# A change to a kernel

A Trainium2 kernel in raw Bass. Each change is traced through the code before it is run; then its result is given, and at the end why.

## The inputs

From the reference program:

~~~python
kernel_name = 'mk_adj_seq_d1_adj_128_027991'
_drawn_inputs = setup_inputs
def setup_inputs(seed: int = 0):
    np.random.seed(seed)
    _w = jnp.asarray
    def _rec_inputs():
        import jax
        import jax.numpy as jnp
        _gk = jax.random.key(seed)
        x = -0.003407 + 1.001 * jax.random.normal(jax.random.fold_in(_gk, 1), (3327, 128), jnp.float32)
        _a = jax.random.bernoulli(jax.random.fold_in(_gk, 2), 0.00120228, (3327, 3327))
        adj = _a.astype(jnp.int32)
        return x, adj
    x, adj = _rec_inputs()
    def _L0_gnn_setup():
        import jax, jax.numpy as jnp
        import numpy as np
        LAYER_IDX = 2
        T = 5
        K = 2
        EXP_DILATION = False
        QUANTILES = (0.25, 0.5, 0.75)
        SELF_RATIO = 0.5
        USE_SELF = True
        RESIDUAL = True
        key = jax.random.key(seed)
        kx, ka, kw = jax.random.split(key, 3)
        N, D = (1024, 128)
        x = jax.random.normal(kx, (N, D), dtype=jnp.float32)
        A = (jax.random.uniform(ka, (N, N)) < 0.05).astype(jnp.int32)
        W = jax.random.normal(kw, (D, D), dtype=jnp.float32) / np.sqrt(D).astype(np.float32)
        b = jnp.zeros((D,), dtype=jnp.float32)
        return {'x': x, 'A': A, 'W': W, 'b': b}
    _L0_gnn_all = _L0_gnn_setup()
    _L0_gnn_in = {k: v for k, v in _L0_gnn_all.items() if k in ('W', 'b', )}
    del _L0_gnn_all
    return {
        "x": x,
        "adj": adj,
        "L0_gnn_W": _L0_gnn_in["W"],
        "L0_gnn_b": _L0_gnn_in["b"],
    }
def setup_inputs(seed=0):
    import zlib
    import numpy as np
    out = dict(_drawn_inputs(seed))
    spreads = {'L0_gnn_b': (0.0, 0.1)}
    factors = {}
    for name, (base, spread) in spreads.items():
        noise = np.random.default_rng([zlib.crc32(name.encode()), seed]).standard_normal(out[name].shape)
        drawn = base * np.exp(spread * noise) if base else spread * noise
        out[name] = jnp.asarray(drawn.astype(out[name].dtype))
    for name, factor in factors.items():
        out[name] = (out[name] * factor).astype(out[name].dtype)
    return out
~~~

## The kernel

This version passes the check below. Parts that the changes do not touch are left out, as marked.

~~~python
from contextlib import ExitStack
import concourse.bass as bass
import numpy as np
from concourse import mybir
F32 = mybir.dt.float32
BF16 = mybir.dt.bfloat16
I32 = mybir.dt.int32
U32 = mybir.dt.uint32
ALU = mybir.AluOpType
ACT = mybir.ActivationFunctionType
AX = mybir.AxisListType
P = 128
D = 128
NT = 26
NP = NT * P
BLOCKS = ((0, 3), (3, 6), (6, 9), (9, 12), (12, 15), (15, 18), (18, 22), (22, 26))
COUNT_FIRST = (7, 12, 14, 18, 19)
NB = len(BLOCKS)
PAIRS = 3
ALONE = 2 * PAIRS
LAST = NB - 1
# ... lines 22 to 27 left out
SW = NP // STRIPS
HW = SW // 2
QW = SW // 4
QSTEP = 256
ID_BITS = 10
KEYS = 8
MID = 16
# ... lines 35 to 37 left out
NDUMMY = NB * P + MID
ROWS = DUMMY + NDUMMY
# ... lines 40 to 46 stand in the diff
def block_of(t):
    return next(b for b, (first, end) in enumerate(BLOCKS) if first <= t < end)
# ... lines 49 to 52 left out
def build(nc, N, x_table, xT_in, adj, wT_in, b, flag_rows, out):
    with ExitStack() as ctx:
        def sb(name, shape, dt):
            return ctx.enter_context(nc.sbuf_tensor(name, shape, dt))
        def psum(name, shape, dt=F32):
            return ctx.enter_context(nc.psum_tensor(name, shape, dt))
        def sem(name):
            return ctx.enter_context(nc.semaphore(name))
# ... lines 61 to 64 left out
        w_pool = sb("w_pool", [P, D], F32)
# ... lines 66 to 70 left out
        ident = sb("ident", [P, P], F32)
        ones_bf = sb("ones_bf", [P, P], BF16)
        ones_f = sb("ones_f", [P, P], F32)
        before, whole = [sb("before", [P, P], BF16)[:]], [sb("whole", [P, P], BF16)[:]]
# ... lines 75 to 83 left out
        dummy_row = sb("dummy_row", [P, NB + 1], F32)
# ... lines 85 to 115 left out
        bound_s = [sb(f"bound_s{i}", [P, 2], F32) for i in range(2)]
# ... lines 117 to 125 left out
        gath_s = [sb(f"gath_s{i}", [P, KEYS, D], F32) for i in range(2)]
# ... lines 127 to 130 left out
        pick = sb("pick", [P, 3, D], F32)
        a_low, a_sum = order[:, 0:4, :], pick[:, 0:2, :]
        agg = sb("agg", [P, NB, D], F32)
        spots = [sb(f"spots{i}", [P, 3 * P], F32) for i in range(2)]
        comb = [sb(f"comb{i}", [P, WIDE * P], F32) for i in range(2)]
        y_sb = sb("y_sb", [P, D], F32)
        res = [sb(f"res{i}", [P, WIDE, D], F32) for i in range(2)]
        mrec = sb("mrec", [MID, 35], F32)
        mwords = sb("mwords", [MID, 32], I32)
# ... lines 140 to 144 left out
        mtop = sb("mtop", [MID, MID], F32)
        mgone = sb("mgone", [MID, 3], F32)
# ... lines 147 to 165 stand in the diff
        bad = sb("bad", [P, NB + 2 * NT], F32)
        bad_t = sb("bad_t", [P, 2, NB], F32)
        places = sb("places", [P, NT, 2], F32)
        negative = sb("negative", [P, 2 * NT], F32)
        slow_sum = sb("slow_sum", [P, 1], F32)
        slow_n = sb("slow_n", [P, 1], I32)
# ... lines 172 to 184 left out
        late_spots = free[:, 0:4 * WIDE * P].rearrange("p (b r) -> p b r", b=4)
        mval = free[:, 4 * WIDE * P:5 * WIDE * P].rearrange("p (g m s) -> p g m s", g=2, m=MID)
# ... lines 187 to 189 left out
        msort = quads_a[:, 0, 0:2, :].rearrange("p g (m s) -> p g m s", s=8)
# ... lines 191 to 198 left out
        def late_at(b):
            return late_pairs[:, b - 2, :] if b < 4 else late_spots[:, b - 4, 0:rows_of(b)]
        ps_w = [[psum(f"ps_w{i}{h}", [P, 512]) for h in range(2)] for i in range(2)]
        ps_place = psum("ps_place", [P, 512])
        ps_out = [psum(f"ps_out{i}", [P, 512]) for i in range(2)]
        ps_comb = psum("ps_comb", [P, 512])
        ps_class = [bank[:, 0:NT].rearrange("p (t c) -> p t c", c=2) for bank in (ps_place, ps_out[1])]
        ps_mid = ps_w[0][0][:, 0:NB]
        ps_mT = ps_w[0][0][:, 256:512]
# ... lines 208 to 216 stand in the diff
        s_step = sem("vector_step")
        s_bzero = sem("bias_rows_cleared")
# ... lines 219 to 224 left out
        s_kept = sem("places_kept")
        s_class = sem("rows_classed")
        s_place = sem("places_counted")
        s_hot = sem("hot_ready")
        s_w = sem("words_filled")
        s_wread = sem("words_read")
        s_ismid = sem("mid_flags_ready")
        s_midsum = sem("mid_flags_summed")
# ... lines 233 to 238 stand in the diff
        s_rows = sem("rows_of_slots_ready")
        s_spots = sem("spots_ready")
        s_near = sem("distances_ready")
        s_spots_late = sem("late_spots_ready")
        s_pads = sem("pads_written")
        s_gath_a = sem("rows_a_gathered")
        s_gath_b = [sem(f"rows_b_gathered{i}") for i in range(2)]
        s_gath_s = [sem(f"rows_alone_gathered{i}") for i in range(2)]
# ... lines 247 to 259 stand in the diff
        s_scat = sem("mid_rows_added")
        s_mkeys = sem("mid_keys_ready")
        s_mspread = sem("mid_keys_spread")
        s_mdiag = sem("mid_weights_ready")
        s_mwide = sem("mid_weights_spread")
        s_mrow = sem("mid_rows_ready")
# ... lines 266 to 268 left out
        s_slps = sem("slow_count_in_psum")
# ... lines 270 to 273 left out
        s_mval = sem("mid_values_ready")
        s_magg = sem("mid_agg_ready")
        s_myps = sem("mid_y_in_psum")
        s_my = sem("mid_y_ready")
        s_slsum = sem("slow_summed")
        s_sln = sem("slow_count_ready")
# ... lines 280 to 290 left out
        def _(sp):
            def load(t):
                if t >= RING:
                    sp.wait_ge(s_sq, t - RING + 1)
                if t >= IN_FLIGHT:
                    u = t - IN_FLIGHT
                    sp.wait_ge(s_adj[u % RING], 16 * (u // RING + 1))
                sp.dma_start(adj_ring[t % RING][:], adj[t * P:(t + 1) * P, :]).then_inc(s_adj[t % RING], 16)
            def write_out(u):
                first, end = BLOCKS[u]
                sp.wait_ge(s_res, u + 1)
                sp.dma_start(out[first * P:end * P, :].rearrange("(t p) d -> p t d", p=P),
                             res[u % 2][:, 0:end - first, :]).then_inc(s_out[u], 16)
            for t in range(NT):
                load(t)
            sp.dma_start(xT[:, 0:EARLY * P], xT_in[:, 0:EARLY * P]).then_inc(s_xT, 16)
            sp.dma_start(xT[:, EARLY * P:NP], xT_in[:, EARLY * P:NP]).then_inc(s_xT_late, 16)
# ... lines 308 to 315 stand in the diff
                    sp.wait_ge(s_res, LAST + 1)
                else:
# ... lines 318 to 323 stand in the diff
                sp.wait_ge(s_out[LAST], 32)
                sp.wait_ge(s_scat, 16)
                sp.dma_start(flag_rows[0:NP].rearrange("(t p) -> p t", p=P), over_i[:],
                             allow_slow_non_contiguous=True).then_inc(s_slsc, 16)
                sp.wait_ge(s_slbad, 16 * (NB + 1))
                sp.dma_start(slow_row, flag_rows[0:N].rearrange("(a n) -> a n", a=1)).then_inc(s_slin, 16)
                sp.wait_ge(s_slin, 16)
                with sp.Fori(0, N) as r:
                    is_slow = sp.value_load(slow_row[0:1, bass.ds(r, 1)], min_val=0, max_val=1)
                    with sp.If(is_slow > 0):
                        sp.dma_start(a_row[:, 0:N], adj[bass.ds(r, 1), 0:N].broadcast_to([P, N])).then_inc(s_ra, 16)
                        sp.wait_ge(s_ro, 1)
                        sp.sem_clear(s_ro)
                        sp.dma_start(out[bass.ds(r, 1), :].rearrange("a d -> d a"), out_col[:],
                                     allow_slow_non_contiguous=True).then_inc(s_rw, 16)
                        sp.wait_ge(s_rw, 16)
                        sp.sem_clear(s_rw)
            for u in range(LAST):
                sp.wait_ge(s_out[u], 16)
            sp.wait_ge(s_out[LAST], 32)
            sp.wait_ge(s_scat, 16)
        @block.gpsimd
        def _(pool):
            steps = [0]
            def step(ins):
                steps[0] += 1
                ins.then_inc(s_pool_step, 1)
                pool.wait_ge(s_pool_step, steps[0])
# ... lines 352 to 380 left out
            numbers(meta[:, :, 1], [[P, NT]], 0, 0)
            step(numbers(meta[:, :, 2], [[0, NT]], 0, 1))
            nc.gpsimd.sem_inc(s_const, 1)
            step(nc.gpsimd.memset(ident[:], 0.0))
# ... lines 385 to 390 stand in the diff
            numbers(row_nos[:], [[1, WIDE * P]], 1, 0)
            numbers(row_base[:, 0:ALONE + 1], [[3 * P, ALONE + 1]], -1, 0)
            nc.gpsimd.memset(row_base[:, LAST:NB], float(BLOCKS[LAST][0] * P - 1))
            numbers(dummy_row[:], [[P, NB + 1]], DUMMY, 1)
# ... lines 395 to 404 left out
            nc.gpsimd.sem_inc(s_const, 1)
# ... lines 406 to 425 left out
            gather_alone(1)
            pool.wait_ge(s_midx, 1)
# ... lines 428 to 435 stand in the diff
            pool.wait_ge(s_my, 1)
# ... lines 437 to 442 stand in the diff
                flags = flag_rows.rearrange("(r a) -> r a", a=1)
                for c in range(NB + 1):
# ... lines 445 to 450 left out
        def _(act):
# ... lines 452 to 466 left out
            def write_pads(j):
                act.wait_ge(s_first, j - 1)
                nc.scalar.activation(gath_b[j % 2][:, KEYS - 2:KEYS, :], pads[:], ACT.Copy).then_inc(s_pads, 1)
            def comb_copy(b):
                n = rows_of(b)
                act.wait_ge(s_combps, b + 1)
                if b >= 2:
                    act.wait_ge(s_outps, b - 1)
                nc.scalar.activation(comb[b % 2][:, 0:n], ps_comb[:, 0:n], ACT.Copy).then_inc(s_comb, 1)
            def out_copy(b):
# ... lines 477 to 480 left out
                nc.scalar.activation(res[b % 2][:, 0:n, :], ps_out[b % 2][:, 0:n * D].rearrange("p (t d) -> p t d", d=D),
                                     ACT.Copy).then_inc(s_res, 1)
            def find_spots(b):
                at = late_at(b)
                act.wait_ge(s_rows, b // 2 + 1 if b < ALONE else b - PAIRS + 1)
                nc.scalar.activation(at, row_nos[:, 0:rows_of(b)], ACT.Square, bias=row_use[:, b:b + 1],
                                     scale=-1.0).then_inc(s_near, 1)
                act.wait_ge(s_near, b - 1)
                nc.scalar.activation(at, at, ACT.Relu, bias=ones_f[:, 0:1], scale=-1.0).then_inc(s_spots_late, 1)
# ... lines 490 to 494 left out
            for t in range(NT):
# ... lines 496 to 499 left out
                if t == 8:
                    act.wait_ge(s_vconst, 1)
                    for u in range(2):
                        last = nc.scalar.activation(mgath[:, u, :], mid_pads[:], ACT.Copy)
                    last.then_inc(s_mpads, 1)
# ... lines 505 to 509 left out
            find_spots(2)
            find_spots(3)
# ... lines 512 to 520 stand in the diff
            find_spots(7)
            out_copy(3)
# ... lines 523 to 527 left out
            nc.scalar.activation(mspots[:], row_nos[0:MID, :], ACT.Square, bias=mlast[:, 2:3],
                                 scale=-1.0).then_inc(s_mnear, 1)
            act.wait_ge(s_mnear, 1)
            nc.scalar.activation(mspots[:], mspots[:], ACT.Relu, bias=ones_f[0:MID, 0:1],
                                 scale=-1.0).then_inc(s_mspots, 1)
# ... lines 533 to 535 left out
            for sign in range(2):
                for u in range(2):
                    last = nc.scalar.activation(
                        mval[:, sign, :, u * 8:u * 8 + 8],
                        ps_mT[:, u * P:(u + 1) * P].rearrange("p (m s) -> p m s", s=8), ACT.Copy,
                        scale=-1.0 if sign else 1.0)
            last.then_inc(s_mval, 1)
# ... lines 543 to 551 stand in the diff
                                 ACT.Copy).then_inc(s_res, 1)
        @block.tensor
        def _(pe):
            def count_places(t):
                pe.wait_ge(s_class, t + 1)
                b = block_of(t)
                first = BLOCKS[b][0]
                at = place_of(t)
                nc.tensor.matmul(at, level_row, level[:, t, :], start=True, stop=False, skip_group_check=True)
                for u in range(first, t + 1):
                    up = before if u == t else whole
                    if b < ALONE:
                        six = b % 2
                        nc.tensor.matmul(at, up[0], classes[:, u, :], start=False, stop=False, skip_group_check=True)
                        last = nc.tensor.matmul(at[:, six:six + 1], up[1], classes[:, u, 1 - six:2 - six],
                                                start=False, stop=(u == t), skip_group_check=True)
                    else:
                        last = nc.tensor.matmul(at[:, 0:1], up[0], classes[:, u, 0:1], start=False, stop=(u == t),
                                                skip_group_check=True)
                last.then_inc(s_place, 1)
            def number_words(b):
                if b >= 2:
                    pe.wait_ge(s_wread, b - 1)
                for h in range(2):
                    part = slice(h * HW, (h + 1) * HW)
                    nc.tensor.matmul(ps_w[b % 2][h][:, 0:HW], unit_rows[:], word_no[:, part],
                                     start=True, stop=False, skip_group_check=True)
            def fill_words(t):
                b = block_of(t)
                end = t == last_tile(b)
                pe.wait_ge(s_hot, t + 1)
                for s in range(STRIPS):
                    for h in range(2):
                        first = s * SW + h * HW
                        last = nc.tensor.matmul(ps_w[b % 2][h][:, 0:HW], hot[t % 3][:, s, :],
# ... lines 587 to 591 left out
                last.then_inc(s_w, 1)
            def count_mid():
                pe.wait_ge(s_midsum, 1)
                nc.tensor.matmul(ps_mid, before[0], is_mid[:], start=True, stop=False, skip_group_check=True)
                nc.tensor.matmul(ps_mid[:, 1:NB], whole[0], mid_sum[:, 0:NB - 1], start=False, stop=True,
                                 skip_group_check=True).then_inc(s_mplace, 1)
            def collect_mid():
                pe.wait_ge(s_mhot, 1)
                for b in range(NB):
# ... lines 601 to 611 stand in the diff
                else:
                    pe.wait_ge(s_spots_late, b - 1)
                    at = late_at(b)
                if b >= 1:
                    pe.wait_ge(s_comb, b)
                nc.tensor.matmul(ps_comb[:, 0:rows_of(b)], agg[:, b, :], at, start=True, stop=True).then_inc(s_combps, 1)
            def own_part(b):
                first, end = BLOCKS[b]
# ... lines 620 to 626 left out
                if b == 1:
                    pe.wait_ge(s_kept, 1)
                if b >= 2:
                    pe.wait_ge(s_res, b - 1)
                bank = ps_out[b % 2]
# ... lines 632 to 637 left out
            def listed_part(b):
                first, end = BLOCKS[b]
                pe.wait_ge(s_comb, b + 1)
                for t in range(end - first):
                    last = nc.tensor.matmul(ps_out[b % 2][:, t * D:(t + 1) * D], comb[b % 2][:, t * P:(t + 1) * P],
                                            w_pool[:], start=False, stop=True, skip_group_check=True)
                last.then_inc(s_outps, 1)
            last_first, last_end = BLOCKS[LAST]
            def last_bank(t):
                return ps_out[1 - t // 2][:, t % 2 * D:t % 2 * D + D]
            def own_part_last():
                pe.wait_ge(s_res, LAST)
                for h in range(2):
                    nc.tensor.matmul(ps_out[1 - h][:, 0:2 * D], ones_bf[0:3 * SPACE, :],
                                     b_parts[:, 0:2, :].rearrange("p t d -> p (t d)"), start=True, stop=False,
                                     skip_group_check=True)
                for t in range(WIDE):
                    nc.tensor.matmul(last_bank(t), xT[:, (last_first + t) * P:(last_first + t + 1) * P], w_dense[:],
                                     start=False, stop=False, skip_group_check=True)
# ... lines 657 to 671 stand in the diff
                    pe.wait_ge(s_my, 1)
                for t in range(2 * h, 2 * h + 2):
# ... lines 674 to 683 stand in the diff
            pe.wait_ge(s_const, 1)
            count_places(0)
            for t in range(NT):
                if t + 1 < NT and t in COUNT_FIRST:
# ... lines 688 to 712 left out
            turn(5)
            pe.wait_ge(s_mkeys, 1)
# ... lines 715 to 742 stand in the diff
                pe.wait_ge(s_slin, 16)
                with pe.Fori(0, N) as r:
                    is_slow = pe.value_load(slow_row[0:1, bass.ds(r, 1)], min_val=0, max_val=1)
                    with pe.If(is_slow > 0):
                        pe.wait_ge(s_rc, 1)
                        pe.sem_clear(s_rc)
                        nc.tensor.matmul(ps_comb[:, 0:1], wT[:], comb_col[:], start=True, stop=True).then_inc(s_rp, 1)
        @block.vector
        def _(dve):
            v = nc.vector
            steps = [0]
            def did(ins):
                steps[0] += 1
                ins.then_inc(s_step, 1)
                return steps[0]
            def need(n):
                dve.wait_ge(s_step, n)
            def step(ins):
                need(did(ins))
# ... lines 762 to 770 left out
            def prepare():
# ... lines 772 to 791 left out
                dve.sem_inc(s_vconst, 1)
            def place_rows(t):
# ... lines 794 to 805 left out
                last.then_inc(s_hot, 1)
            def list_words(b):
# ... lines 808 to 813 left out
                dve.sem_inc(s_wread, 1)
            def find_keys(blocks):
# ... lines 816 to 820 left out
                v.tensor_scalar(is_mid[:, first:end], n, 11.0, 2.0, ALU.is_ge, ALU.mult).then_inc(s_ismid, 1)
# ... lines 822 to 862 left out
            def list_pair(j):
# ... lines 864 to 869 left out
                dve.sem_inc(s_idx_a, 1)
# ... lines 871 to 874 left out
                dve.sem_inc(s_idx_b, 1)
# ... lines 876 to 881 left out
                dve.sem_inc(s_rows, 1)
            def list_alone(i):
# ... lines 884 to 895 left out
                dve.sem_inc(s_rows, 1)
# ... lines 897 to 899 left out
            def place_mid():
                dve.wait_ge(s_mplace, 1)
                v.tensor_tensor(hot_mid[:], slot_code[:, 0:MID].unsqueeze(1).broadcast_to([P, NB, MID]),
                                ps_mid.unsqueeze(2).broadcast_to([P, NB, MID]), ALU.is_equal).then_inc(s_mhot, 1)
                did(v.tensor_scalar(bad_t[:, 1, :], ps_mid, float(MID - OUT_OF_CLASS), None, ALU.is_lt))
            def low_high(dst_lo, dst_hi, a, c):
                if dst_lo is not None:
                    last = v.tensor_tensor(dst_lo, a, c, ALU.min)
                if dst_hi is not None:
                    last = v.tensor_tensor(dst_hi, a, c, ALU.max)
                did(last)
            def layer_done():
                need(steps[0])
            def pool_a(j):
# ... lines 914 to 921 left out
                dve.sem_inc(s_agg_a, 1)
# ... lines 923 to 931 left out
            def merge_quads():
                A, B, S = quads_a, quads_b, merged
# ... lines 934 to 940 left out
            def merge_middle():
                S = merged
                low_high(S[:, 4:6, :], S[:, 6:8, :], S[:, 10:12, :], S[:, 0:2, :])
                layer_done()
            def pool_b_ends():
                S, T = merged, order
                v.tensor_tensor(T[:, 3, :], S[:, 3, :], S[:, 4, :], ALU.max)
                step(v.tensor_tensor(T[:, 0:3, :], S[:, 3:8:2, :], S[:, 4:9:2, :], ALU.min))
            def pool_b_picks(j):
                T = order
# ... lines 951 to 953 left out
                v.tensor_tensor(agg[hi, 2 * j, :], pick[hi, 0, :], pick[hi, 1, :], ALU.add)
                step(v.tensor_tensor(agg[lo, 2 * j + 1, :], pick[lo, 0, :], pick[lo, 1, :], ALU.add))
                dve.sem_inc(s_agg_b, 1)
            def gathered_b(j):
# ... lines 958 to 970 stand in the diff
                v.tensor_copy(res[LAST % 2][:, 2:4, :],
                              ps_out[0][:, 0:2 * D].rearrange("p (t d) -> p t d", d=D)).then_inc(s_res_late, 1)
            for t in range(NT):
# ... lines 974 to 995 left out
                if t == 12:
                    gathered_b(0)
                    sort_pairs(gath_b[0])
                    dve.sem_inc(s_first, 1)
# ... lines 1000 to 1008 left out
                if t == 19:
                    gathered_b(1)
                    sort_pairs(gath_b[1])
                    dve.sem_inc(s_first, 1)
# ... lines 1013 to 1022 left out
                if t == 23:
                    pool_a(2)
                    gathered_b(2)
                    sort_pairs(gath_b[0])
                    dve.sem_inc(s_first, 1)
# ... lines 1028 to 1036 stand in the diff
            list_alone(1)
            place_mid()
            pool_b_picks(2)
            S, T = merged, order
            gath = gath_s[0]
            pg = gath[:].rearrange("p (a c) d -> p a c d", c=2)
            pb = quads_b[:].rearrange("p q (h c) d -> p (q h) c d", c=2)
            qa = quads_a[:].rearrange("p q (h c) d -> p q h (c d)", h=2)
            qb = quads_b[:].rearrange("p q (h c) d -> p q h (c d)", h=2)
            n = mrec[:, 0:1]
# ... lines 1047 to 1059 stand in the diff
            need(g1)
            g2 = did(v.scalar_tensor_tensor(out=mgone[:, 1:2], in0=n, scalar=14.0, in1=mgone[:, 0:1], op0=ALU.is_ge,
                                            op1=ALU.add))
# ... lines 1063 to 1073 left out
            A, B = quads_a, quads_b
# ... lines 1075 to 1102 left out
            dve.sem_inc(s_mkeys, 1)
            counted = did(v.tensor_reduce(mcount[:], mfound[:], AX.X, ALU.add))
            need(both)
            did(v.tensor_tensor(T[:, 3:5, :], S[:, 3:6:2, :], S[:, 4:7:2, :], ALU.max))
# ... lines 1107 to 1150 stand in the diff
            bad_rows = bad[:, NB:].rearrange("p (t c) -> p t c", c=2)
            signs = negative[:].rearrange("p (t c) -> p t c", c=2)
            did(v.tensor_scalar(negative[:], places[:].rearrange("p t c -> p (t c)"), 0.0, None, ALU.is_lt))
            did(v.scalar_tensor_tensor(out=bad_t[:, 0, :], in0=counts, scalar=6.0, in1=valid[:], op0=ALU.is_ge,
# ... lines 1155 to 1159 left out
            v.scalar_tensor_tensor(out=bad_rows[:, first_alone:NT, :], in0=alone_rows,
                                   scalar=float(P - OUT_OF_CLASS), in1=signs[:, first_alone:NT, :],
                                   op0=ALU.is_ge, op1=ALU.mult)
            did(v.tensor_tensor(bad[:, 0:NB], bad_t[:, 0, :], bad_t[:, 1, :], ALU.subtract))
# ... lines 1164 to 1209 stand in the diff
                restart()
                step(v.tensor_copy(flag_t[:], dummy_row[:]))
                step(v.tensor_tensor(flag_t[:, 0:NB], rec[:, :, 1], rec[:, :, 2], ALU.add))
                step(v.tensor_tensor(flag_t[:, 0:NB], flag_t[:, 0:NB], dummy_row[:, 0:NB], ALU.subtract))
# ... lines 1214 to 1280 left out
    N = x.shape[0]
# ... lines 1282 to 1299 left out
    N = x.shape[0]
# ... lines 1301 to 1310 left out
~~~

## The check

Each version is built for the chip and then run in the instruction-level simulator with its race detector on. The run must end, and the outputs must be finite and agree with the reference within bounds. A version can fail by a data race, a semaphore race, a deadlock, NaN or inf, wrong values, a read of memory that it has not written, or a refusal by the build. The simulator fills memory that was never written with NaN and refuses most reads of bytes that still belong to an earlier tile.

## Change 1, to the kernel above

~~~diff
--- before.py
+++ after.py
@@ -40,7 +40,7 @@
 BIG = float(np.finfo(np.float32).max)
 THIRD_HALF = float(np.float32(0.5) * np.float32(1.0 / 3.0))
 UNIT = float(1 << ID_BITS)
-WARM = 24
+WARM = 12
 WARM_LATE = 3
 WIDE = 4
 EARLY = BLOCKS[3][1]
@@ -147,19 +147,20 @@
         mfound = sb("mfound", [MID, MID], F32)
         mcount = sb("mcount", [MID, 1], F32)
         mless2 = sb("mless2", [MID, 1], F32)
-        mvalid = sb("mvalid", [MID, 2], F32)
+        mvalid = sb("mvalid", [MID, 1], F32)
+        medge = sb("medge", [MID, 2], F32)
+        msign = sb("msign", [MID, 3], F32)
         mbad = sb("mbad", [MID, 1], F32)
         moff = sb("moff", [MID, 1], F32)
         mrow = sb("mrow", [MID, 1], U32)
         mlast = sb("mlast", [MID, 4], F32)
         mkeys = sb("mkeys", [MID, MID], F32)
-        mdiag = sb("mdiag", [MID, 2, MID], F32)
+        mweigh = sb("mweigh", [MID, 7], F32)
+        mdiag = sb("mdiag", [MID, 5, MID], F32)
         msel = sb("msel", [P, 2, 8], F32)
         midx_f = sb("midx_f", [P, 2], F32)
         midx = sb("midx", [P, 2], U32)
         mgath = sb("mgath", [P, 2, D], F32)
-        mwt = sb("mwt", [P, 4, MID], F32)
-        mscale = sb("mscale", [P, MID], F32)
         mpart = sb("mpart", [P, MID, 5], F32)
         maggT = sb("maggT", [P, MID], F32)
         my = sb("my", [MID, D], F32)
@@ -208,9 +209,8 @@
         ps_mrec = ps_w[0][1][0:MID, 0:35]
         ps_my = ps_w[0][1][0:MID, 128:128 + D]
         ps_slow = ps_place[:, 96:97]
-        ps_y = ps_w[1][0][:, 0:D]
         ps_mkeys = ps_place[:, 64:64 + MID]
-        ps_mn = ps_w[0][1][:, 256:256 + 2 * MID]
+        ps_mn = ps_w[0][1][:, 256:256 + 5 * MID].rearrange("p (q m) -> p q m", m=MID)
         s_const = sem("pool_constants_ready")
         s_vconst = sem("vector_constants_ready")
         s_pool_step = sem("pool_step")
@@ -233,6 +233,7 @@
         s_mplace = sem("mid_places_counted")
         s_mhot = sem("mid_hot_ready")
         s_mrec = sem("mid_rows_collected")
+        s_mcopy = sem("mid_rows_copied")
         s_idx_a = sem("indices_a_ready")
         s_idx_b = sem("indices_b_ready")
         s_idx_s = sem("indices_alone_ready")
@@ -247,13 +248,12 @@
         s_first = sem("slots_b_read")
         s_agg_a = sem("agg_a_ready")
         s_agg_b = sem("agg_b_ready")
-        s_agg_s = sem("agg_alone_ready")
-        s_picks = sem("last_values_picked")
+        s_agg_s = sem("agg_last_ready")
+        s_picks = sem("values_alone_picked")
         s_res_late = sem("last_half_of_out_ready")
         s_combps = sem("comb_in_psum")
         s_comb = sem("comb_ready")
-        s_yps = sem("last_sums_in_psum")
-        s_y = sem("last_sums_ready")
+        s_comb_late = sem("last_half_of_comb_ready")
         s_outps = sem("out_in_psum")
         s_res = sem("out_ready")
         s_out = [sem(f"out_written{b}") for b in range(NB)]
@@ -308,8 +308,6 @@
             sp.dma_start(b_col[:], b.rearrange("(d a) -> d a", a=1)).then_inc(s_b_in, 16)
             for u in range(LAST):
                 write_out(u)
-            sp.wait_ge(s_sln, 1)
-            n_slow = sp.value_load(slow_n[0:1, 0:1], min_val=0, max_val=N)
             for h in range(2):
                 at = (BLOCKS[LAST][0] + 2 * h) * P
                 if h == 0:
@@ -318,6 +316,8 @@
                     sp.wait_ge(s_res_late, 1)
                 sp.dma_start(out[at:at + 2 * P, :].rearrange("(t p) d -> p t d", p=P),
                              res[LAST % 2][:, 2 * h:2 * h + 2, :]).then_inc(s_out[LAST], 16)
+            sp.wait_ge(s_sln, 1)
+            n_slow = sp.value_load(slow_n[0:1, 0:1], min_val=0, max_val=N)
             with sp.If(n_slow > 0):
                 for u in range(LAST):
                     sp.wait_ge(s_out[u], 16)
@@ -385,6 +385,10 @@
             nc.gpsimd.affine_select(out=ident[:], in_=ident[:], compare_op=ALU.not_equal, fill=1.0, base=0,
                                     pattern=[[-1, P]], channel_multiplier=1)
             nc.gpsimd.memset(ones_f[:], 1.0)
+            for k in range(2):
+                nc.gpsimd.memset(medge[:, k:k + 1], 15.0 - 2 * k)
+            for k in range(3):
+                nc.gpsimd.memset(msign[:, k:k + 1], 1.0 if k == 1 else -1.0)
             numbers(slot_no[:], [[1, MID]], 0, 0)
             for s in range(STRIPS):
                 nc.gpsimd.memset(bit_mask[:, s:s + 1], (1 << (ID_BITS + s)) + (1 << ID_BITS) - 1)
@@ -428,8 +432,6 @@
             pool.wait_ge(s_mpads, 1)
             for u in range(2):
                 gather(mgath, midx, u, s_mgath)
-            pool.wait_ge(s_sln, 1)
-            n_slow = pool.value_load(slow_n[0:1, 0:1], min_val=0, max_val=N)
             for b in range(LAST):
                 pool.wait_ge(s_out[b], 16)
             pool.wait_ge(s_mrow, 1)
@@ -437,6 +439,8 @@
             nc.gpsimd.indirect_dma_start(
                 out, bass.IndirectOffsetOnAxis(ap=mrow[:], axis=0), my[:], None,
                 bounds_check=ROWS - 1, oob_is_err=True, compute_op=ALU.add).then_inc(s_scat, 16)
+            pool.wait_ge(s_sln, 1)
+            n_slow = pool.value_load(slow_n[0:1, 0:1], min_val=0, max_val=N)
             with pool.If(n_slow > 0):
                 pool.wait_ge(s_slsc, 16)
                 pool.wait_ge(s_slidx, 1)
@@ -512,9 +516,16 @@
             find_spots(4)
             find_spots(5)
             find_spots(6)
+            act.wait_ge(s_hot, NT)
+            for k in range(2):
+                last = nc.scalar.activation(places[:, k:NT:2, :], ps_class[k], ACT.Copy)
+            last.then_inc(s_kept, 1)
             comb_copy(1)
             out_copy(0)
             out_copy(1)
+            act.wait_ge(s_mrec, 1)
+            nc.scalar.activation(mrec[:], ps_mrec, ACT.Copy)
+            nc.scalar.activation(mwords[:], ps_mrec[:, 3:35], ACT.Copy, scale=UNIT).then_inc(s_mcopy, 1)
             comb_copy(2)
             out_copy(2)
             comb_copy(3)
@@ -543,9 +554,7 @@
             act.wait_ge(s_myps, 1)
             nc.scalar.activation(my[:], ps_my, ACT.Copy).then_inc(s_my, 1)
             act.wait_ge(s_combps, NB)
-            nc.scalar.activation(comb[LAST % 2][:, 0:P], ps_comb[:, 0:P], ACT.Copy).then_inc(s_comb, 1)
-            act.wait_ge(s_yps, 1)
-            nc.scalar.activation(y_sb[:], ps_y, ACT.Copy).then_inc(s_y, 1)
+            nc.scalar.activation(comb[LAST % 2][:, 0:2 * P], ps_comb[:, 0:2 * P], ACT.Copy).then_inc(s_comb, 1)
             act.wait_ge(s_outps, LAST + 1)
             act.wait_ge(s_out[LAST - 2], 16)
             nc.scalar.activation(res[LAST % 2][:, 0:2, :], ps_out[1][:, 0:2 * D].rearrange("p (t d) -> p t d", d=D),
@@ -601,11 +610,8 @@
                     last = nc.tensor.matmul(ps_mrec, hot_mid[:, b, :], rec[:, b, :], start=(b == 0), stop=(b == NB - 1))
                 last.then_inc(s_mrec, 1)
             def turn(b):
-                if b < ALONE:
-                    pe.wait_ge(s_agg_a, b // 2 + 1)
-                    pe.wait_ge(s_agg_b, b // 2 + 1)
-                else:
-                    pe.wait_ge(s_agg_s, b - ALONE + 1)
+                pe.wait_ge(s_agg_a, b // 2 + 1)
+                pe.wait_ge(s_agg_b, b // 2 + 1)
                 if b < 2:
                     pe.wait_ge(s_spots, b + 1)
                     at = spots[b][:]
@@ -657,15 +663,20 @@
             def keep_busy(n):
                 for _ in range(n):
                     nc.tensor.matmul(ps_w[1][1][:, 0:HW], ones_bf[:], sq_ring[0][:, 0:HW], start=True, stop=True)
-            def turn_last():
-                pe.wait_ge(s_comb, LAST)
+            def turn_alone():
+                pe.wait_ge(s_spots_late, ALONE - 1)
+                pe.wait_ge(s_comb, ALONE)
                 for k, part in enumerate((order[:, 1, :], pick[:, 0, :], pick[:, 1, :])):
                     pe.wait_ge(s_picks, k + 1)
-                    last = nc.tensor.matmul(ps_comb[:, 0:P], part, ident[:], start=(k == 0), stop=(k == 2))
+                    last = nc.tensor.matmul(ps_comb[:], part, late_at(ALONE), start=(k == 0), stop=(k == 2))
                 last.then_inc(s_combps, 1)
-            def weigh_last():
-                pe.wait_ge(s_comb, NB)
-                nc.tensor.matmul(ps_y, comb[LAST % 2][:, 0:P], w_pool[:], start=True, stop=True).then_inc(s_yps, 1)
+            def turn_last():
+                pe.wait_ge(s_spots_late, LAST - 1)
+                pe.wait_ge(s_comb, LAST)
+                pe.wait_ge(s_agg_s, 1)
+                for h, bank in enumerate((ps_comb, ps_w[1][0])):
+                    nc.tensor.matmul(bank[:, 0:2 * P], agg[:, LAST, :], late_spots[:, 3, 2 * h * P:(2 * h + 2) * P],
+                                     start=True, stop=True).then_inc(s_combps, 1)
             def long_part(h):
                 if h == 0:
                     pe.wait_ge(s_mspots, 1)
@@ -674,10 +685,12 @@
                     nc.tensor.matmul(last_bank(t), mspots[:, t * P:(t + 1) * P], my[:], start=False, stop=False,
                                      skip_group_check=True)
             def listed_part_last():
-                pe.wait_ge(s_spots_late, LAST - 1)
-                pe.wait_ge(s_y, 1)
                 for t in range(WIDE):
-                    last = nc.tensor.matmul(last_bank(t), late_spots[:, 3, t * P:(t + 1) * P], y_sb[:], start=False,
+                    if t == 0:
+                        pe.wait_ge(s_comb, NB)
+                    if t == 2:
+                        pe.wait_ge(s_comb_late, 1)
+                    last = nc.tensor.matmul(last_bank(t), comb[LAST % 2][:, t * P:(t + 1) * P], w_pool[:], start=False,
                                             stop=True, skip_group_check=True)
                     if t % 2:
                         last.then_inc(s_outps, 1)
@@ -715,28 +728,27 @@
             nc.tensor.matmul(ps_mkeys, spread[:], mkeys[:], start=True, stop=True).then_inc(s_mspread, 1)
             listed_part(5)
             own_part(6)
+            turn_alone()
             pe.wait_ge(s_mdiag, 1)
-            nc.tensor.matmul(ps_mn, ones_f[0:MID, :], mdiag[:].rearrange("p a m -> p (a m)"), start=True,
-                             stop=True).then_inc(s_mwide, 1)
-            turn(6)
+            nc.tensor.matmul(ps_w[0][1][:, 256:256 + 5 * MID], ones_f[0:MID, :],
+                             mdiag[:].rearrange("p q m -> p (q m)"), start=True, stop=True).then_inc(s_mwide, 1)
             listed_part(6)
-            pe.wait_ge(s_slsum, 1)
-            nc.tensor.matmul(ps_slow, ones_f[:], slow_sum[:], start=True, stop=False)
-            nc.tensor.matmul(ps_slow, ones_f[0:MID, :], mbad[:], start=False, stop=True).then_inc(s_slps, 1)
-            own_part_last()
             pe.wait_ge(s_mgath, 32)
             for u in range(2):
                 last = nc.tensor.transpose(ps_mT[:, u * P:(u + 1) * P], mgath[:, u, :], ident[:])
             last.then_inc(s_mT, 1)
+            own_part_last()
             keep_busy(WARM)
             pe.wait_ge(s_magg, 1)
             nc.tensor.matmul(ps_my, maggT[:], wT[:], start=True, stop=True).then_inc(s_myps, 1)
             keep_busy(WARM_LATE)
+            for h in range(2):
+                long_part(h)
             turn_last()
-            long_part(0)
-            weigh_last()
-            long_part(1)
             listed_part_last()
+            pe.wait_ge(s_slsum, 1)
+            nc.tensor.matmul(ps_slow, ones_f[:], slow_sum[:], start=True, stop=False)
+            nc.tensor.matmul(ps_slow, ones_f[0:MID, :], mbad[:], start=False, stop=True).then_inc(s_slps, 1)
             pe.wait_ge(s_sln, 1)
             n_slow = pe.value_load(slow_n[0:1, 0:1], min_val=0, max_val=N)
             with pe.If(n_slow > 0):
@@ -958,13 +970,19 @@
                 dve.wait_ge(s_gath_b[j % 2], KEYS * 16 * (j // 2 + 1))
             def pick_last():
                 S, T = merged, order
+                dve.wait_ge(s_combps, ALONE + 1)
                 v.tensor_tensor(T[:, 3:5, :], S[:, 3:6:2, :], S[:, 4:7:2, :], ALU.max)
-                v.tensor_tensor(T[:, 0:3, :], S[:, 3:8:2, :], S[:, 4:9:2, :], ALU.min).then_inc(s_picks, 1)
-                dve.wait_ge(s_picks, 1)
-                v.scalar_tensor_tensor(out=pick[:, 0, :], in0=T[:, 0, :], scalar=bound_s[1][:, 0:1],
-                                       in1=T[:, 3, :], op0=ALU.max, op1=ALU.min).then_inc(s_picks, 1)
+                step(v.tensor_tensor(T[:, 0:3, :], S[:, 3:8:2, :], S[:, 4:9:2, :], ALU.min))
+                first = did(v.scalar_tensor_tensor(out=pick[:, 0, :], in0=T[:, 0, :], scalar=bound_s[1][:, 0:1],
+                                                   in1=T[:, 3, :], op0=ALU.max, op1=ALU.min))
                 v.scalar_tensor_tensor(out=pick[:, 1, :], in0=T[:, 4, :], scalar=bound_s[1][:, 1:2],
-                                       in1=T[:, 2, :], op0=ALU.max, op1=ALU.min).then_inc(s_picks, 1)
+                                       in1=T[:, 2, :], op0=ALU.max, op1=ALU.min)
+                need(first)
+                step(v.tensor_tensor(pick[:, 2, :], pick[:, 0, :], T[:, 1, :], ALU.add))
+                v.tensor_tensor(agg[:, LAST, :], pick[:, 2, :], pick[:, 1, :], ALU.add).then_inc(s_agg_s, 1)
+            def copy_comb_half():
+                dve.wait_ge(s_combps, NB + 1)
+                v.tensor_copy(comb[LAST % 2][:, 2 * P:4 * P], ps_w[1][0][:, 0:2 * P]).then_inc(s_comb_late, 1)
             def copy_last_half():
                 dve.wait_ge(s_outps, LAST + 2)
                 dve.wait_ge(s_out[LAST - 2], 16)
@@ -1028,9 +1046,6 @@
                 if t == 24:
                     sort_quads()
                     merge_quads()
-            for k in range(2):
-                last = v.tensor_copy(places[:, k:NT:2, :], ps_class[k])
-            last.then_inc(s_kept, 1)
             merge_middle()
             pool_b_ends()
             list_words(7)
@@ -1047,13 +1062,10 @@
             flat = mcodes[:].rearrange("p w s -> p (w s)")
             dve.wait_ge(s_gath_s[0], KEYS * 16)
             did(v.tensor_tensor(pb[:, :, 0, :], pg[:, :, 0, :], pg[:, :, 1, :], ALU.min))
-            dve.wait_ge(s_mrec, 1)
-            step(v.tensor_copy(mrec[:], ps_mrec))
-            whole = did(v.tensor_scalar(mwords[:], mrec[:, 3:35], UNIT, None, ALU.mult))
+            dve.wait_ge(s_mcopy, 1)
             g1 = did(v.tensor_scalar(mgone[:, 0:1], n, 12.0, 5.0, ALU.is_ge, ALU.add))
             v.tensor_scalar(mless2[:], n, -2.0, None, ALU.add)
             pairs = did(v.tensor_tensor(pb[:, :, 1, :], pg[:, :, 0, :], pg[:, :, 1, :], ALU.max))
-            need(whole)
             coded = did(v.tensor_tensor(mcodes[:], mwords[:].unsqueeze(2).broadcast_to([MID, 32, STRIPS]),
                                         bit_mask[0:MID, :].unsqueeze(1).broadcast_to([MID, 32, STRIPS]),
                                         ALU.bitwise_and))
@@ -1107,44 +1119,72 @@
             need(counted)
             checked = did(v.scalar_tensor_tensor(out=mvalid[:, 0:1], in0=mcount[:], scalar=mgone[:, 2:3],
                                                  in1=mless2[:], op0=ALU.subtract, op1=ALU.is_equal))
-            v.tensor_scalar(mdiag[:, 0, :], ident[0:MID, 0:MID], n, None, ALU.mult)
             row = did(v.tensor_tensor(mlast[:, 0:1], mrec[:, 1:2], mrec[:, 2:3], ALU.add))
-            ends = did(v.tensor_tensor(T[:, 0:3, :], S[:, 3:8:2, :], S[:, 4:9:2, :], ALU.min))
+            v.tensor_tensor(T[:, 0:3, :], S[:, 3:8:2, :], S[:, 4:9:2, :], ALU.min).then_inc(s_picks, 1)
             need(checked)
-            scaled = did(v.tensor_scalar(mvalid[:, 1:2], mvalid[:, 0:1], THIRD_HALF, None, ALU.mult))
+            scaled = did(v.tensor_scalar(mweigh[:, 4:7], msign[:], mvalid[:, 0:1], THIRD_HALF, ALU.mult, ALU.mult))
             did(v.scalar_tensor_tensor(out=mbad[:], in0=n, scalar=11.0, in1=mvalid[:, 0:1], op0=ALU.is_ge,
                                        op1=ALU.subtract))
+            need(scaled)
+            fourth = did(v.scalar_tensor_tensor(out=mweigh[:, 0:4:2], in0=medge[:], scalar=n, in1=mweigh[:, 5:7],
+                                                op0=ALU.is_le, op1=ALU.mult))
             need(row)
             early = did(v.scalar_tensor_tensor(out=mlast[:, 1:2], in0=mlast[:, 0:1], scalar=float(BLOCKS[LAST][0] * P),
                                                in1=mvalid[:, 0:1], op0=ALU.is_lt, op1=ALU.mult))
             inside = did(v.scalar_tensor_tensor(out=mlast[:, 2:3], in0=mlast[:, 0:1],
                                                 scalar=float(1 - BLOCKS[LAST][0] * P), in1=mvalid[:, 0:1], op0=ALU.add,
                                                 op1=ALU.mult))
+            need(fourth)
+            weighed = did(v.tensor_tensor(mweigh[:, 1:4:2], mweigh[:, 5:7], mweigh[:, 0:4:2], ALU.subtract))
             did(v.tensor_tensor(moff[:], mlast[:, 0:1], dummy_row[0:MID, NB:NB + 1], ALU.subtract))
-            need(ends)
-            did(v.scalar_tensor_tensor(out=pick[:, 0, :], in0=T[:, 0, :], scalar=bound_s[0][:, 0:1],
-                                       in1=T[:, 3, :], op0=ALU.max, op1=ALU.min))
-            need(scaled)
-            step(v.tensor_scalar(mdiag[:, 1, :], ident[0:MID, 0:MID], mvalid[:, 1:2], None, ALU.mult))
-            dve.sem_inc(s_mdiag, 1)
-            picked = did(v.scalar_tensor_tensor(out=pick[:, 1, :], in0=T[:, 4, :], scalar=bound_s[0][:, 1:2],
-                                                in1=T[:, 2, :], op0=ALU.max, op1=ALU.min))
+            dve.wait_ge(s_picks, 1)
+            v.scalar_tensor_tensor(out=pick[:, 0, :], in0=T[:, 0, :], scalar=bound_s[0][:, 0:1],
+                                   in1=T[:, 3, :], op0=ALU.max, op1=ALU.min).then_inc(s_picks, 1)
+            need(weighed)
+            v.tensor_tensor(mdiag[:], ident[0:MID, 0:MID].unsqueeze(1).broadcast_to([MID, 5, MID]),
+                            mweigh[:, 0:5].unsqueeze(2).broadcast_to([MID, 5, MID]), ALU.mult).then_inc(s_mdiag, 1)
+            v.scalar_tensor_tensor(out=pick[:, 1, :], in0=T[:, 4, :], scalar=bound_s[0][:, 1:2],
+                                   in1=T[:, 2, :], op0=ALU.max, op1=ALU.min).then_inc(s_picks, 1)
             need(early)
             v.scalar_tensor_tensor(out=mrow[:], in0=moff[:], scalar=mlast[:, 1:2],
                                    in1=dummy_row[0:MID, NB:NB + 1], op0=ALU.mult, op1=ALU.add).then_inc(s_mrow, 1)
             need(inside)
             dve.sem_inc(s_mlast, 1)
-            need(picked)
-            summed = did(v.tensor_tensor(pick[:, 2, :], pick[:, 0, :], pick[:, 1, :], ALU.add))
             dve.wait_ge(s_mspread, 1)
             chosen = did(v.tensor_tensor(msel[:], ps_mkeys.rearrange("p (u c) -> p u c", c=8),
                                          own_slot[:].unsqueeze(1).broadcast_to([P, 2, 8]), ALU.mult))
-            need(summed)
-            v.tensor_tensor(agg[:, ALONE, :], pick[:, 2, :], T[:, 1, :], ALU.add).then_inc(s_agg_s, 1)
             need(chosen)
             chosen = did(v.tensor_reduce(midx_f[:], msel[:], AX.X, ALU.add))
             need(chosen)
             v.tensor_copy(midx[:], midx_f[:]).then_inc(s_midx, 1)
+            dve.wait_ge(s_gath_s[1], KEYS * 16)
+            pg = gath_s[1][:].rearrange("p (a c) d -> p a c d", c=2)
+            low_high(pb[:, :, 0, :], pb[:, :, 1, :], pg[:, :, 0, :], pg[:, :, 1, :])
+            layer_done()
+            low_high(qa[:, :, 0, :], qa[:, :, 1, :], qb[:, :, 0, :], qb[:, :, 1, :])
+            layer_done()
+            low_high(B[:, :, 1, :], B[:, :, 2, :], A[:, :, 1, :], A[:, :, 2, :])
+            layer_done()
+            low_high(S[:, 3:11:7, :], S[:, 1:9:7, :], B[:, 0, 1:3, :], B[:, 1, 1:3, :])
+            low_high(S[:, 11, :], None, A[:, 0, 3, :], A[:, 1, 3, :])
+            low_high(None, S[:, 0, :], A[:, 0, 0, :], A[:, 1, 0, :])
+            layer_done()
+            low_high(S[:, 4:6, :], S[:, 6:8, :], S[:, 10:12, :], S[:, 0:2, :])
+            layer_done()
+            dve.wait_ge(s_mval, 1)
+            for m in range(MID):
+                for sign in range(2):
+                    last = v.max(msort[:, sign, m, :], mval[:, sign, m, :])
+            did(last)
+            layer_done()
+            dve.wait_ge(s_mwide, 1)
+            v.tensor_tensor(mpart[:, :, 0:4].rearrange("p m (s c) -> p s m c", c=2), msort[:, :, :, 4:6],
+                            ps_mn[:, 0:4, :].rearrange("p (s c) m -> p s m c", c=2), ALU.mult)
+            did(v.tensor_tensor(mpart[:, :, 4], msort[:, 1, :, 7], ps_mn[:, 4, :], ALU.mult))
+            layer_done()
+            v.tensor_reduce(maggT[:], mpart[:], AX.X, ALU.add).then_inc(s_magg, 1)
+            pick_last()
+            dve.wait_ge(s_kept, 1)
             counts = rec[:, :, 0]
             first_alone = BLOCKS[ALONE][0]
             pair_rows, alone_rows = places[:, 0:first_alone, :], places[:, first_alone:NT, :]
@@ -1164,46 +1204,10 @@
             layer_done()
             did(v.tensor_tensor(over_i[:], bad_rows[:, :, 0], bad_rows[:, :, 1], ALU.add))
             v.tensor_reduce(slow_sum[:], bad[:], AX.X, ALU.add).then_inc(s_slsum, 1)
-            dve.wait_ge(s_gath_s[1], KEYS * 16)
-            pg = gath_s[1][:].rearrange("p (a c) d -> p a c d", c=2)
-            low_high(pb[:, :, 0, :], pb[:, :, 1, :], pg[:, :, 0, :], pg[:, :, 1, :])
-            layer_done()
-            low_high(qa[:, :, 0, :], qa[:, :, 1, :], qb[:, :, 0, :], qb[:, :, 1, :])
-            dve.wait_ge(s_mwide, 1)
-            did(v.tensor_copy(mscale[:], ps_mn[:, MID:2 * MID]))
-            layer_done()
-            low_high(B[:, :, 1, :], B[:, :, 2, :], A[:, :, 1, :], A[:, :, 2, :])
-            for q, (edge, op) in enumerate(((13.0, ALU.is_ge), (13.0, ALU.is_lt), (15.0, ALU.is_lt), (15.0, ALU.is_ge))):
-                last = v.scalar_tensor_tensor(out=mwt[:, q, :], in0=ps_mn[:, 0:MID], scalar=edge,
-                                              in1=mscale[:], op0=op, op1=ALU.mult)
-            did(last)
-            layer_done()
+            copy_comb_half()
+            copy_last_half()
             dve.wait_ge(s_slps, 1)
             v.tensor_copy(slow_n[:], ps_slow).then_inc(s_sln, 1)
-            low_high(S[:, 3:11:7, :], S[:, 1:9:7, :], B[:, 0, 1:3, :], B[:, 1, 1:3, :])
-            low_high(S[:, 11, :], None, A[:, 0, 3, :], A[:, 1, 3, :])
-            low_high(None, S[:, 0, :], A[:, 0, 0, :], A[:, 1, 0, :])
-            layer_done()
-            low_high(S[:, 4:6, :], S[:, 6:8, :], S[:, 10:12, :], S[:, 0:2, :])
-            layer_done()
-            dve.wait_ge(s_mval, 1)
-            for m in range(MID):
-                for sign in range(2):
-                    last = v.max(msort[:, sign, m, :], mval[:, sign, m, :])
-            did(last)
-            layer_done()
-            for q, (sign, at, part) in enumerate(((1, 4, 0), (1, 5, 1), (0, 5, 2), (0, 4, 3))):
-                if sign:
-                    v.scalar_tensor_tensor(out=mpart[:, :, q], in0=msort[:, 1, :, at], scalar=-1.0,
-                                           in1=mwt[:, part, :], op0=ALU.mult, op1=ALU.mult)
-                else:
-                    v.tensor_tensor(mpart[:, :, q], msort[:, 0, :, at], mwt[:, part, :], ALU.mult)
-            did(v.scalar_tensor_tensor(out=mpart[:, :, 4], in0=msort[:, 1, :, 7], scalar=-1.0,
-                                       in1=mscale[:], op0=ALU.mult, op1=ALU.mult))
-            layer_done()
-            v.tensor_reduce(maggT[:], mpart[:], AX.X, ALU.add).then_inc(s_magg, 1)
-            pick_last()
-            copy_last_half()
             dve.wait_ge(s_sln, 1)
             n_slow = dve.value_load(slow_n[0:1, 0:1], min_val=0, max_val=N)
             with dve.If(n_slow > 0):
~~~

### Trace

**Step 1. Inventory.**
- Constants: `WARM` goes from 24 to 12.
- SBUF: `mvalid` becomes [16,1]. `medge`, `msign` and `mweigh` are new, `mdiag` becomes [16,5,16], and `mwt` and `mscale` go.
- PSUM: `ps_y` goes. `ps_mn` becomes columns 256:336 of `ps_w[0][1]`.
- Semaphores: `s_mcopy` and `s_comb_late` come, `s_yps` and `s_y` go. `s_agg_s` and `s_picks` swap blocks.
- SP and Pool: the `slow_n` loads move after the last output writes and after the scatter. Pool gains five memsets.
- ACT: takes over the `places`, `mrec` and `mwords` copies. The last comb copy is 256 wide and the y copy is gone.
- PE: `turn_alone` and a new two-bank `turn_last`. The transposes precede `own_part_last`, and the slow sum comes last.
- DVE: new weights, a three-part pick for block 6, a sum for block 7, `copy_comb_half`, and the statistics moved late.

**Step 2. Places copy.** ACT waits `s_hot` for NT = 26 and reads `ps_class`, columns 0:26 of `ps_place` and `ps_out[1]`. Could PE or DVE still touch those banks? `s_hot` 26 follows DVE's place handling, which needs the PE counts. The next write to `ps_out[1]` is `own_part(1)`, behind `pe.wait_ge(s_kept, 1)`. `ps_mkeys` in `ps_place` is written after `turn(5)`. DVE's read of `places` now has `dve.wait_ge(s_kept, 1)`. The shapes are [P,13,2] on both sides.

**Step 3. Does the later `s_kept` form a cycle?** ACT reaches it after `find_spots(6)`, which needs `s_rows` 4, that is three pairs plus `list_alone(0)`. PE's order between `fill_words(25)` and `own_part(1)` stands in left-out lines. No printed line makes `list_alone(0)` depend on `own_part(1)`.

**Step 4. Mid record copy.** ACT waits `s_mrec` after `out_copy(1)` and before `comb_copy(2)`. DVE's `place_mid` is ahead of its own `s_mcopy` wait and needs only `s_mplace`. Does PE place `collect_mid` behind anything that needs `s_comb` 3? Those lines are left out, so no cycle can be shown. `mrec` is written before the incrementing `mwords` activation on a strict FIFO engine. The `mwords` values are integers after the scale by 1024, and ACT may read PSUM and write an int32 SBUF tile. The next PE write of `ps_w[0][1]` waits `s_mdiag`, which follows `s_mcopy`. The old local `whole` is gone along with its printed `need(whole)`.

**Step 5. New weights.** Let w = valid × THIRD_HALF. `msign` is (-1, 1, -1), so `mweigh[:,4:7]` = (-w, w, -w). `medge` is (15, 13).
- Columns 0 and 2 = (15 <= n)·w and -(13 <= n)·w.
- Columns 1 and 3 = w minus column 0 = (n<15)·w, and -w minus column 2 = -(n<13)·w.

The product maps (s,c) to q = 2s+c.
- Sign 0 slot 4 takes n>=15, and slot 5 takes n<15.
- Sign 1 slot 4 takes -(n>=13), and slot 5 takes -(n<13).
- Slot 7 of sign 1 takes -w.

The removed code pairs (1,4,part 0), (1,5,part 1), (0,5,part 2), (0,4,part 3), which gives the same five terms in another order. The chain `need(checked)`, `need(scaled)`, `need(fourth)`, `need(weighed)` orders each read-after-write.

**Step 6. Operand legality.** The output view of `mpart` has free dims (2,16,2) with steps 2, 5, 1. The `ps_mn` view has steps 32, 1, 16. That is three free dims beside the partition, which fits the three 3-D patterns of the tensor-tensor layout described in the Trainium skill, "DVE: scalar operands, raw-bit mode, write accounting and state across instructions", if the partition is not counted among them. Only one input is PSUM. The 80 columns of `ps_mn` end at 336 of 512. `start=True` clears bits and not data, and `ps_my` (128:256) is written after `s_magg`, which follows DVE's read of `ps_mn`.

**Step 7. Pool constants.** `medge` and `msign` are written between `ones_f` and `dummy_row`, before the later `s_const` increment. DVE already uses the later `dummy_row`. The exact closing step is left out, but the new memsets precede it in the same sequence.

**Step 8. Block 6 picks.** `T[:,0:3]` gives `s_picks` 1, pick 0 gives 2, and pick 1 gives 3. `T[:,3:5]` is ordered by `need(checked)`, a later counted instruction. PE sums `order[:,1]`, pick 0 and pick 1 against `late_at(6)`, 512 columns and one bank. It waits `s_spots_late` 5 (blocks 2 to 6) and `s_comb` 6. DVE rewrites `order` and `pick` only in `pick_last`, behind `s_combps` 7. Turns 0 to 5 give six increments and `turn_alone` the seventh, so no PE read is overtaken.

**Step 9. Block 7.** `pick_last` writes T and steps, then writes pick 0 and pick 1. Before the sum it has `need(first)`, and `step` on the sum comes after pick 1 was issued. The final addition therefore sees both. `turn_last` waits `s_agg_s` 1, `s_comb` 7 and `s_spots_late` 6. It writes `ps_comb` and `ps_w[1][0]`, raising `s_combps` to 8 and 9. ACT waits 8 and reads `ps_comb`; DVE waits 9 and reads `ps_w[1][0]`, so the banks differ. DVE's last `list_words(7)` read of `ps_w[1][0]` precedes `s_agg_s`.

**Step 10. comb halves.** Could DVE overwrite `comb[1]` while `listed_part(5)` reads it? `s_combps` 9 comes from a PE matmul issued after those, and the skill page on TensorE states that matmuls complete in program order. ACT's half is covered by `s_combps` 8 likewise. PE waits `s_comb` 8 at t=0 and `s_comb_late` at t=2.

**Step 11. Output banks.** t=0,1 use `ps_out[1]` and raise `s_outps` to 8; t=2,3 use `ps_out[0]` and raise it to 9. ACT and DVE read accordingly. `own_part_last` opens both banks before `long_part`, and only `listed_part_last` follows.

**Step 12. Sort buffers moved earlier.** `msort` lies in `quads_a`. The `v.max` writes come after the layers that read A, each ended by `layer_done()`. Of the sort buffers `pick_last` reads only `merged`, so it survives. `mpart` waits `s_mwide`, which PE raises after `turn_alone`, whose three picks all precede DVE's wait.

**Step 13. Tail cycles.** PE raises `s_mT` after `s_mgath` 32, and Pool's gather needs `s_midx`, set before DVE waits `s_mval`. DVE raises `s_slsum`, then copies comb, then waits `s_outps` 9. PE meets `s_slsum` only after the listed part, and DVE waits `s_slps` after that. SP writes the last block before `s_sln`. Pool's scatter still waits every earlier `s_out`, plus `s_mrow` and `s_my`. No circle appears.

**Step 14. Weighing.** No printed line yields a fault. The riskiest new access is DVE's half copy into `comb[LAST % 2]`, closed by `dve.wait_ge(s_combps, NB + 1)`. The remaining doubt is the unseen place of `collect_mid` relative to `comb_copy(2)`, with the three-dimensional product after it. The forecast is a pass.

Verdict before the run: it passes the check (chance of passing: 77 in 100).

### Result

The version failed with a data race.

~~~text
RaceCondition: Single-core race (core 0)
READ(moff) without proper synchronization with prior op WRITE(moff) which is DVE instruction #358, but this READ is only synchronized with DVE instructions through #357.
Prior Instruction I-2030 : DVE TensorTensor out=[dt.float32@moff_set:[[1, 16], [1, 1]]] in=[dt.float32@mlast_set:[[4, 16], [1, 1]], dt.float32@dummy_row_set+8:[[9, 16], [1, 1]]] op=AluOpType.subtract  update:S[vector_step]++1
Current Instruction I-2037 : DVE TensorScalarPtr wait:S[vector_step]>=235 out=[dt.uint32@mrow_set:[[1, 16], [1, 1]]] in=[dt.float32@moff_set:[[1, 16], [1, 1]], dt.float32@mlast_set+1:[[4, 16], [1, 1]], dt.float32@dummy_row_set+8:[[9, 16], [1, 1]]] op0=AluOpType.mult reverse0=False op1=AluOpType.add reverse1=False apply_transpose=False is_tensor_scalar_addr=False is_scalar_tensor_tensor=True is_tensor_tensor_scan=False negate_second_output=False  update:S[mid_rows_ready]++1
~~~

## Trying a fix

The message says that the DVE write of `moff`, instruction #358, is not finished for certain when the `mrow` instruction I-2037 reads it; DVE is covered only through #357. The `did` of `moff` stands just after `weighed`, and its count is thrown away. `early`, `inside`, `weighed` and `moff` take successive counts, so `need(early)`, which is the printed wait for 235, stops three counts short, and `need(weighed)` stops at #357. The waits on `s_picks` do not cover it either: the counted first increment comes before `moff`. The removed `step(v.tensor_scalar(mdiag[:, 1, :], ...))` waited for a later count and so covered `moff` by the way; the change replaced it by a product that increments only `s_mdiag`. The repair can wait for the count of `moff`. Doing so in place of `need(early)` also covers the earlier `early` and `inside`. The other new chains wait for their own producers.

~~~diff
--- before.py
+++ after.py
@@ -1137,5 +1137,5 @@
             need(fourth)
             weighed = did(v.tensor_tensor(mweigh[:, 1:4:2], mweigh[:, 5:7], mweigh[:, 0:4:2], ALU.subtract))
-            did(v.tensor_tensor(moff[:], mlast[:, 0:1], dummy_row[0:MID, NB:NB + 1], ALU.subtract))
+            offset = did(v.tensor_tensor(moff[:], mlast[:, 0:1], dummy_row[0:MID, NB:NB + 1], ALU.subtract))
             dve.wait_ge(s_picks, 1)
             v.scalar_tensor_tensor(out=pick[:, 0, :], in0=T[:, 0, :], scalar=bound_s[0][:, 0:1],
@@ -1146,5 +1146,5 @@
             v.scalar_tensor_tensor(out=pick[:, 1, :], in0=T[:, 4, :], scalar=bound_s[0][:, 1:2],
                                    in1=T[:, 2, :], op0=ALU.max, op1=ALU.min).then_inc(s_picks, 1)
-            need(early)
+            need(offset)
             v.scalar_tensor_tensor(out=mrow[:], in0=moff[:], scalar=mlast[:, 1:2],
                                    in1=dummy_row[0:MID, NB:NB + 1], op0=ALU.mult, op1=ALU.add).then_inc(s_mrow, 1)
~~~

The `mrow` instruction then waits for the count raised by `moff` itself, which comes after those of `early` and `inside`, so all its inputs are complete. No count changes and no tile grows; the awaited instruction is already issued on the same engine, so no cycle arises. The remaining risk is a fault that this one hid, in the block 7 sum, the comb halves or the moved tail. Those orders close in the printed lines, and a pass is likely. Chance of passing: 85 in 100.

The patched version passed the check.

The pass confirms that the added wait closes the reported race and that it hid no second fault that the check finds. It says nothing of a chip, where the patched version was not run. The patch cures the fault for the check: DVE now waits for the subtract's own count. The whole change is kept. `need(inside)` now follows a wait for a later count and is redundant, but harmless. The code shows no other place to mend.

## Why change 1 failed

The deciding rule, shown by the message, is that DVE program order alone does not order a same-engine read after write. The Trainium skill's page on VectorE agrees that such a read can be stale, and measured that one intervening DVE op removes the staleness. Three stand here: pick 0, `mdiag` and pick 1.

On a chip. Only the checker objects to this; by the code and the pages no harm to the result on a chip follows (not run).

The trace in hindsight. No step visited `moff`. Step 5 listed four `need` calls and said they order "each read-after-write"; that holds for the new weights it treats, and `moff` lies outside them. The `mrow` read, fed by the same hunk's subtract, was never counted. Step 13 then used `s_mrow` as settled.

Listing the waits that left with the removed lines, then numbering the `did` calls from `early` to the subtract, would have exposed the gap under the unchanged `need(early)`.

Step 1 also missed this regrouping. Step 14's claim that no printed line yields a fault is false. Step 9 stands: the `step` on the sum waits for the count of an instruction issued after pick 1, and that wait covers pick 1 too. The patched version keeps that ordering, and the checker accepted it.

To carry over. When a change removes a wait on one DVE instruction, or moves its increment to another semaphore, recheck every later read whose operand was written before that wait, including in unchanged lines. It is enough that some wait still standing before the read, on whichever semaphore, is for an increment by the writer or by a later DVE compute instruction.
